# A change to a kernel

A Trainium2 kernel in raw Bass. Each change is traced through the code before it is run; then its result is given, and at the end why.

## The reference

~~~python
import numpy as np
import jax
import jax.numpy as jnp
def _softmax(x, axis=-1):
    return jax.nn.softmax(x, axis=axis)
def _gelu(x):
    return jax.nn.gelu(x, approximate=True)
def _silu(x):
    return jax.nn.silu(x)
def _sigmoid(x):
    return jax.nn.sigmoid(x)
def _layernorm(x, axis=-1, eps=1e-05):
    m = jnp.mean(x, axis=axis, keepdims=True)
    v = jnp.var(x, axis=axis, keepdims=True)
    return (x - m) / jnp.sqrt(v + eps)
def _scatter_add(tgt, idx, src, axis=0):
    return tgt.at[idx].add(src)
def _segment_sum(src, seg, n):
    return jax.ops.segment_sum(src, seg, n)
kernel_name = 'mk_macaron_d1_jaxref_r8_ea3c8a'
def setup_inputs(seed: int=0):
    np.random.seed(seed)
    _w = jnp.asarray
    def _L0_attn_setup():
        import jax, jax.numpy as jnp
        import numpy as np
        B, S, D_MODEL = (2, 256, 128)
        NUM_HEADS, ATTN_DIM = (16, 64)
        key = jax.random.key(seed)
        ks = jax.random.split(key, 9)
        scale = 1.0 / np.sqrt(D_MODEL)
        states = jax.random.normal(ks[0], (B, S, D_MODEL), dtype=jnp.float32)
        Wq = jax.random.normal(ks[1], (D_MODEL, NUM_HEADS * ATTN_DIM), dtype=jnp.float32) * scale
        bq = jnp.zeros((NUM_HEADS * ATTN_DIM,), dtype=jnp.float32)
        Wk = jax.random.normal(ks[2], (D_MODEL, NUM_HEADS * ATTN_DIM), dtype=jnp.float32) * scale
        bk = jnp.zeros((NUM_HEADS * ATTN_DIM,), dtype=jnp.float32)
        Wv = jax.random.normal(ks[3], (D_MODEL, NUM_HEADS * ATTN_DIM), dtype=jnp.float32) * scale
        bv = jnp.zeros((NUM_HEADS * ATTN_DIM,), dtype=jnp.float32)
        Wo = jax.random.normal(ks[4], (NUM_HEADS * ATTN_DIM, D_MODEL), dtype=jnp.float32) * scale
        bo = jnp.zeros((D_MODEL,), dtype=jnp.float32)
        return {'states': states, 'Wq': Wq, 'bq': bq, 'Wk': Wk, 'bk': bk, 'Wv': Wv, 'bv': bv, 'Wo': Wo, 'bo': bo}
    _L0_attn_in = _L0_attn_setup()
    def _L0_ffn_setup():
        import jax, jax.numpy as jnp
        import numpy as np
        B, S, D = (4, 256, 128)
        E = 8
        DFF = 512
        CAP_FACTOR = 1.25
        key = jax.random.key(seed)
        ks = jax.random.split(key, 4)
        std_gate = float(np.sqrt(0.1 / D))
        inputs = jax.random.normal(ks[0], (B, S, D), dtype=jnp.float32)
        gate_w = jax.random.normal(ks[1], (E, D), dtype=jnp.float32) * std_gate
        w1 = jax.random.normal(ks[2], (E, D, DFF), dtype=jnp.float32) * (1.0 / np.sqrt(D))
        b1 = jnp.zeros((E, DFF), dtype=jnp.float32)
        w2 = jax.random.normal(ks[3], (E, DFF, D), dtype=jnp.float32) * (1.0 / np.sqrt(DFF))
        b2 = jnp.zeros((E, D), dtype=jnp.float32)
        return {'inputs': inputs, 'gate_w': gate_w, 'w1': w1, 'b1': b1, 'w2': w2, 'b2': b2}
    _L0_ffn_in = _L0_ffn_setup()
    _d = {'L0_attn_states': _L0_attn_in['states'], 'L0_attn_Wq': _L0_attn_in['Wq'], 'L0_attn_bq': _L0_attn_in['bq'], 'L0_attn_Wk': _L0_attn_in['Wk'], 'L0_attn_bk': _L0_attn_in['bk'], 'L0_attn_Wv': _L0_attn_in['Wv'], 'L0_attn_bv': _L0_attn_in['bv'], 'L0_attn_Wo': _L0_attn_in['Wo'], 'L0_attn_bo': _L0_attn_in['bo'], 'L0_ffn_gate_w': _L0_ffn_in['gate_w'], 'L0_ffn_w1': _L0_ffn_in['w1'], 'L0_ffn_b1': _L0_ffn_in['b1'], 'L0_ffn_w2': _L0_ffn_in['w2'], 'L0_ffn_b2': _L0_ffn_in['b2']}
    _x0 = _d['L0_attn_states']
    _d['L0_attn_states'] = jax.random.normal(jax.random.fold_in(jax.random.key(seed), 1), (4, 512, 128), dtype=_x0.dtype)
    del _x0
    return _d
def reference(L0_attn_states, L0_attn_Wq, L0_attn_bq, L0_attn_Wk, L0_attn_bk, L0_attn_Wv, L0_attn_bv, L0_attn_Wo, L0_attn_bo, L0_ffn_gate_w, L0_ffn_w1, L0_ffn_b1, L0_ffn_w2, L0_ffn_b2):
    def _L0_attn_ref(states, Wq, bq, Wk, bk, Wv, bv, Wo, bo):
        import jax, jax.numpy as jnp
        import numpy as np
        B, S, D_MODEL = (2, 256, 128)
        NUM_HEADS, ATTN_DIM = (16, 64)
        b, s, _ = states.shape
        h, d = (NUM_HEADS, ATTN_DIM)
        def proj(W, bias):
            y = jnp.tanh(states @ W + bias)
            return y.reshape(b, s, h, d).transpose(0, 2, 1, 3)
        q, k, v = (proj(Wq, bq), proj(Wk, bk), proj(Wv, bv))
        alpha = jnp.einsum('bhqd,bhkd->bhqk', q, k) / jnp.sqrt(jnp.float32(d))
        causal = jnp.tril(jnp.ones((s, s), dtype=bool))
        alpha = jnp.where(causal, alpha, jnp.finfo(jnp.float32).min)
        alpha = jax.nn.softmax(alpha, axis=-1)
        ctx = jnp.einsum('bhqk,bhkd->bhqd', alpha, v)
        ctx = ctx.transpose(0, 2, 1, 3).reshape(b, s, h * d)
        return jnp.tanh(ctx @ Wo + bo)
    def _L0_ffn_ref(inputs, gate_w, w1, b1, w2, b2):
        import jax, jax.numpy as jnp
        import numpy as np
        B, S, D = (4, 256, 128)
        E = 8
        DFF = 512
        CAP_FACTOR = 1.25
        d_model = inputs.shape[-1]
        tokens = inputs.reshape(-1, d_model)
        T = tokens.shape[0]
        num_experts = gate_w.shape[0]
        capacity = int(np.ceil(CAP_FACTOR * T / num_experts))
        logits = jnp.einsum('td,ed->te', tokens.astype(jnp.float32), gate_w)
        probs = jax.nn.softmax(logits, axis=-1)
        expert_idx = jnp.argmax(probs, axis=-1)
        mask = jax.nn.one_hot(expert_idx, num_experts, dtype=jnp.float32)
        ranks = jnp.cumsum(mask, axis=0) - 1.0
        keep = (ranks < capacity) * mask
        pos = ranks.astype(jnp.int32)
        sec_mask = jax.nn.one_hot(pos, capacity, dtype=jnp.float32) * keep[:, :, None]
        combine_weights = probs[:, :, None] * sec_mask
        dispatch = jnp.einsum('tec,td->ecd', sec_mask, tokens)
        h = jax.nn.relu(jnp.einsum('ecd,edh->ech', dispatch, w1) + b1[:, None, :])
        expert_out = jnp.einsum('ech,ehd->ecd', h, w2) + b2[:, None, :]
        ans = jnp.einsum('tec,ecd->td', combine_weights, expert_out)
        return ans.reshape(inputs.shape)
    x = L0_attn_states
    x = x + 0.5 * _L0_ffn_ref(_layernorm(x, axis=-1), L0_ffn_gate_w, L0_ffn_w1, L0_ffn_b1, L0_ffn_w2, L0_ffn_b2)
    x = x + _L0_attn_ref(_layernorm(x, axis=-1), L0_attn_Wq, L0_attn_bq, L0_attn_Wk, L0_attn_bk, L0_attn_Wv, L0_attn_bv, L0_attn_Wo, L0_attn_bo)
    x = x + 0.5 * _L0_ffn_ref(_layernorm(x, axis=-1), L0_ffn_gate_w, L0_ffn_w1, L0_ffn_b1, L0_ffn_w2, L0_ffn_b2)
    return x
_drawn_inputs = setup_inputs
def setup_inputs(seed=0):
    import zlib
    import numpy as np
    out = dict(_drawn_inputs(seed))
    spreads = {'L0_attn_bq': (0.0, 0.685),
     'L0_attn_bk': (0.0, 0.8),
     'L0_attn_bv': (0.0, 0.1),
     'L0_attn_bo': (0.0, 0.1),
     'L0_ffn_b1': (0.0, 0.509),
     'L0_ffn_b2': (0.0, 0.385)}
    factors = {}
    for name, (base, spread) in spreads.items():
        noise = np.random.default_rng([zlib.crc32(name.encode()), seed]).standard_normal(out[name].shape)
        drawn = base * np.exp(spread * noise) if base else spread * noise
        out[name] = jnp.asarray(drawn.astype(out[name].dtype))
    for name, factor in factors.items():
        out[name] = (out[name] * factor).astype(out[name].dtype)
    return out
~~~

## The kernel

This version passes the check below. Parts that the changes do not touch are left out, as marked.

~~~python
from contextlib import ExitStack
import numpy as np
import concourse.bass as bass
from concourse import mybir
F32 = mybir.dt.float32
F16 = mybir.dt.float16
BF16 = mybir.dt.bfloat16
U32 = mybir.dt.uint32
ALU = mybir.AluOpType
ACT = mybir.ActivationFunctionType
X_AXIS = mybir.AxisListType.X
ABSMAX = bass.bass_isa.ReduceOp.max
P = 128
NTOK = 2048
NT = 16
GT = 4
NG = NT // GT
# ... lines 18 to 24 stand in the diff
DFF = 512
FT = DFF // P
NPAIR = 8
HD = 64
# ... lines 29 to 35 stand in the diff
POOL_LOWS = [(0, 0), (0, 1), (2, 0), (2, 1)]
V_LOWS = [(1, 0), (1, 1)]
X_STATS, X_APPLY, X_TURN = {0: 2, 1: 3}, {0: 1, 1: 2, 2: 3}, {1: 1, 2: 2, 3: 3}
B1_COL, BQ_COL, BK_COL, BO_COL, GW_COL, ROWS = 0, 32, 40, 48, 49, 57
class Steps:
    def __init__(self, eng, sem, base, total):
        self.eng, self.sem, self.base, self.total, self.k = eng, sem, base, total, 0
    def done(self, ins):
        self.k += 1
        ins.then_inc(self.sem, 1)
        self.eng.wait_ge(self.sem, self.base + self.k)
    def end(self):
        assert self.k == self.total, (self.k, self.total)
def macaron(nc, x_d, wq, bq, wk, bk, wv, bv, wo, bo, gate_w, w1, b1, w2, b2, out):
    ctx = ExitStack()
    with ctx:
        def sb(name, shape, dt):
            return ctx.enter_context(nc.sbuf_tensor(name, shape, dt))
        def bank(name):
            return ctx.enter_context(nc.psum_tensor(name, [P, 512], F32))
# ... lines 56 to 69 stand in the diff
        Wf = sb("Wf", [P, 4096], F32)
        WH = sb("WH", [P, 4096], F16)
        WL = sb("WL", [P, 4096], F16)
        bvf = sb("bvf", [P, 1024], F32)
        bvs = sb("bvs", [P, 1024], BF16)
# ... lines 75 to 81 stand in the diff
        lower = sb("lower", [P, P], BF16)
        maskn = sb("maskn", [P, P], BF16)
        pick = sb("pick", [P, E], F32)
        ebase = sb("ebase", [P, E], F32)
        tok = sb("tok", [P, NT], F32)
        number = sb("number", [P, NT], U32)
# ... lines 88 to 105 left out
        pr = sb("pr", [P, NT], F32)
# ... lines 107 to 110 left out
        base = sb("base", [P, NT], F32)
        keep = sb("keep", [P, NT], F32)
        slot = sb("slot", [P, NT], F32)
# ... lines 114 to 124 stand in the diff
        hT = [sb(f"hT{u}", [P, FT, CAP], F32) for u in range(2)]
        Y = [sb(f"Y{u}", [P, 3, P], F32) for u in range(2)]
# ... lines 127 to 138 left out
        CT = sb("CT", [P, NPAIR, GN], F32)
        yT = sb("yT", [P, GN], F32)
# ... lines 141 to 160 stand in the diff
            return S[done], len(lows) * s + lows.index((c, h)) + 1
        def score_bank(h, c):
# ... lines 163 to 221 stand in the diff
            pool.memset(identf[:], 0.0).then_inc(S["pool_const"], 1)
            pool.memset(identb[:], 0.0).then_inc(S["pool_const"], 1)
            pool.memset(onesb[:], 1.0).then_inc(S["pool_const"], 1)
            pool.memset(maskn[:], 0.0).then_inc(S["pool_const"], 1)
            pool.memset(lower[:], 1.0).then_inc(S["pool_const"], 1)
            pool.wait_ge(S["pool_const"], 5)
            for m in (identf, identb):
# ... lines 229 to 232 left out
            pool.affine_select(out=lower[:], in_=lower[:], compare_op=ALU.is_ge, fill=0.0, base=0,
                               pattern=[[1, P]], channel_multiplier=-1)
            pool.iota(pick[:], [[-1, E]], base=E, channel_multiplier=0, allow_small_or_imprecise_dtypes=True)
            pool.iota(ebase[:], [[CAP, E]], base=-1, channel_multiplier=0, allow_small_or_imprecise_dtypes=True)
            pool.iota(tok[:], [[P, NT]], base=SLOTS, channel_multiplier=1, allow_small_or_imprecise_dtypes=True)
            pool.iota(number[:], [[P, NT]], base=0, channel_multiplier=1)
# ... lines 239 to 274 stand in the diff
            def low(dst, src, hi, done):
                pool.tensor_tensor(dst, src, hi, ALU.subtract).then_inc(done, 1)
# ... lines 277 to 289 left out
                    p_low(i - 1, 1 - u)
                    v_low(i - 1, 1 - u)
# ... lines 292 to 305 stand in the diff
                    batch_inv_std(0)
            for b in range(2, NG):
# ... lines 308 to 317 left out
        def _(act):
            act.sem_inc(S["yt"], 1)
            act.sem_inc(S["ct_ready"], 1)
            act.dma_start(rows[B1_COL:B1_COL + 32, :], b1.rearrange("e (t p) -> (e t) p", p=P)).then_inc(S["rows_in"], 16)
            act.dma_start(rows[BQ_COL:BQ_COL + 8, :], bq.rearrange("(r p) -> r p", p=P)).then_inc(S["rows_in"], 16)
            act.dma_start(rows[BK_COL:BK_COL + 8, :], bk.rearrange("(r p) -> r p", p=P)).then_inc(S["rows_in"], 16)
            act.dma_start(rows[BO_COL:BO_COL + 1, :], bo.rearrange("(r p) -> r p", p=P)).then_inc(S["rows_in"], 16)
            act.dma_start(rows[GW_COL:GW_COL + 8, :], gate_w).then_inc(S["rows_in"], 16)
            act.dma_start(b2bc[:], b2.rearrange("e d -> (e d)").partition_broadcast(P)).then_inc(S["b2_in"], 16)
            act.wait_ge(S["rt_ps"], 1)
            act.activation(RT[:], pj0[:, 0:ROWS], ACT.Copy).then_inc(S["rt_ready"], 1)
            for k, w in enumerate((wq, wk, wv)):
# ... lines 330 to 342 stand in the diff
            def exp_logits(n, k0, tiles):
                act.wait_ge(S["dl_ready"], n + 1)
                act.activation(el[:, k0:k0 + tiles], dl[:, k0:k0 + tiles], ACT.Exp).then_inc(S["el_ready"], 1)
            def split_x(g):
                act.wait_ge(S["xa_ps"], g + 1)
                act.activation(XH[:, GN * g:GN * g + GN], tT[:], ACT.Copy).then_inc(S["x_hi"], 1)
# ... lines 349 to 355 left out
            for k in range(3):
                if k == 0:
                    act.wait_ge(S["bv_zero"], 1)
                act.dma_start(bvf[32 * k:32 * k + 1, :], bv.rearrange("(a n) -> a n", a=1)).then_inc(S["bv_in"], 16)
# ... lines 360 to 362 left out
            def tanh_qk(i, r):
# ... lines 364 to 367 left out
                act.activation(Tq[u][:], pj0[:], ACT.Tanh, bias=RT[:, BQ_COL + r:BQ_COL + r + 1], scale=unscale).then_inc(S["tq"], 1)
                act.wait_ge(S["k_ps"], i + 1)
                act.activation(Tk[u][:], pj1[:], ACT.Tanh, bias=RT[:, BK_COL + r:BK_COL + r + 1], scale=unscale).then_inc(S["tk"], 1)
            def tanh_v(i, u):
# ... lines 372 to 374 left out
                act.activation(Tv[u][:], pj0[:], ACT.Tanh, scale=unscale).then_inc(S["tv"], 1)
# ... lines 376 to 381 left out
            def exps(s, u, c):
                a, n, _ = CHUNKS[c]
                for h in range(2):
# ... lines 385 to 387 left out
                    act.activation(Pf[u][h][:, a:a + n], score_bank(h, c)[:, 0:n], ACT.Exp, scale=0.125,
                                   bias=pshift[:]).then_inc(S["exp_done"], 1)
            def copy_ct(t, r):
                act.wait_ge(S["ct_ps"], t + 1)
                act.activation(CT[:, r, :], tT[:], ACT.Copy).then_inc(S["ct_ready"], 1)
            def out_tanh(b, ps):
                act.wait_ge(S["wo_ps"], b + 1)
                act.activation(yT[:], ps[:], ACT.Tanh, bias=RT[:, BO_COL:BO_COL + 1]).then_inc(S["yt"], 1)
# ... lines 396 to 427 left out
        def _(pe):
            mm = nc.tensor.matmul
            def transpose_group(src, ps, done):
                for t in range(GT):
                    last = nc.tensor.transpose(ps[:, P * t:P * t + P], src[:, t, 0:P], identf[:])
                last.then_inc(done, 1)
            def logits(g, at, ps, done):
                for t in range(GT):
                    o = E * (GT * at + t)
                    last = mm(ps[:, o:o + E], xT[:, P * (GT * g + t):P * (GT * g + t) + P], RT[:, GW_COL:GW_COL + E],
                              start=True, stop=True)
                if done:
                    last.then_inc(S["logit_ps"], 1)
            def rank_tokens(n, k0, tiles, ps):
                pe.wait_ge(S["mask_ready"], n + 1)
                mm(ps[:, 0:tiles * E], lower[:], mask[:, k0:k0 + tiles, :].rearrange("p t e -> p (t e)"), start=True, stop=False)
                for t in range(tiles - 1):
                    mm(ps[:, E * (t + 1):tiles * E].rearrange("p (t e) -> p t e", e=E), onesb[:],
                       mask[:, k0 + t:k0 + t + 1, :].broadcast_to([P, tiles - 1 - t, E]), start=False, stop=t == tiles - 2)
                for t in range(tiles):
# ... lines 448 to 490 stand in the diff
            pe.wait_ge(S["rt_ready"], 1)
            lbank, rbank = (pj0, cx, sc[2]), (pj1, sc[3], tT)
            def turn_first(g):
                pe.wait_ge(S["xn_ready"], g + 1)
                if g >= 2:
                    pe.wait_ge(S["xt_ready"], g - 1)
                transpose_group(XN[:, GT * g:GT * g + GT], sc[g % 2], S["xt_ps"])
            def first_logits(g, k):
                t0, tiles = FIRST[k]
# ... lines 500 to 513 left out
            def norm_x(g):
                pe.wait_ge(S["xa_ready"], g + 1)
                if g:
                    pe.wait_ge(S["x_lo"], g)
# ... lines 518 to 522 left out
            def qk(i, b, r):
                first = isinstance(i, int) and i == 0
                if r == 0:
                    pe.wait_ge(S["x_lo"], b + 1)
                if not first:
                    pe.wait_ge(S["tv"], i)
                for w, ps, done in ((0, pj0, "q_ps"), (1, pj1, "k_ps")):
                    if w and not first:
                        pe.wait_ge(S["tk"], i)
                    if w and r == 0 and not first:
                        pe.wait_ge(S["rank_read"], NS + b - 1)
                    for t, (wl, xl) in enumerate(TERMS):
                        last = mm(ps[:], wpart(w, wl, r), (XL if xl else XH)[:, bass.ds(GN * b, GN)],
                                  start=t == 0, stop=t == 2)
                    last.then_inc(S[done], 1)
            def v(i, b, r):
                pe.wait_ge(S["tq"], i + 1)
                for t in range(GT):
# ... lines 541 to 543 left out
                    last = mm(o, onesb[:], bvs[:, P * r:P * r + P], start=False, stop=True)
                last.then_inc(S["v_ps"], 1)
            def scores(s, u, c, bank_read=None):
                first = isinstance(s, int) and s == 0
# ... lines 548 to 562 left out
                for h in range(2):
                    for kt in kts:
                        o = KOFF[kt] - a
                        last = mm(score_bank(h, c)[:, o:o + P], identb[:], maskn[:], start=False, stop=kt == kts[-1])
                    last.then_inc(S["s_ps"], 1)
            def context(c, u, h):
# ... lines 569 to 575 left out
                for qt in range(GT):
                    o = (HD + 1) * qt
                    for kt in range(qt + 1):
# ... lines 579 to 581 left out
                        last = mm(cx[:, o:o + HD + 1], Pl[u][h][:, a:a + P], Vh[u][:, kt, h, :], start=False, stop=kt == qt)
                last.then_inc(S["ctx_ps"], 1)
# ... lines 584 to 589 left out
            def project_out(b, ps, first=0, end=NPAIR):
                tt_free(NPAIR * b + end)
                for r in range(first, end):
                    last = mm(ps[:], Wf[:, 3072 + P * r:3072 + P * r + P], CT[:, r, :], start=r == 0, stop=r == NPAIR - 1)
                if end == NPAIR:
                    last.then_inc(S["wo_ps"], 1)
            def turn_out(b):
                pe.wait_ge(S["yt"], b + 2)
                for t in range(GT):
                    last = nc.tensor.transpose(tT[:, P * t:P * t + P], yT[:, P * t:P * t + P], identf[:])
# ... lines 600 to 606 stand in the diff
            def rank_batch(b, ps):
                rank_tokens(NS + b, 0, GT, ps)
# ... lines 609 to 638 left out
            pe.wait_ge(S["w_split"], E)
            pe.wait_ge(S["bv_ready"], 8)
# ... lines 641 to 657 left out
            pe.wait_ge(S["rank_read"], NS + NG - 1)
# ... lines 659 to 672 left out
        def _(dve):
            cnt = {"ln": 0}
            def ln_stats(n, first_tile, k0, tiles):
                s = Steps(dve, S["stat_step"], 2 * n, 2)
                dve.memset(spare[:], 0.0)
                for t in range(tiles):
                    last = dve.bn_stats(st[:, k0 + t, :], X[:, bass.ds(first_tile + t, 1), :].rearrange("p a d -> p (a d)"))
                s.done(last)
                dve.memset(spare[:], 0.0)
                for t in range(k0, k0 + tiles):
                    last = dve.bn_aggr(mv[:, t, :], st[:, t, :])
                s.done(last)
                a = slice(k0, k0 + tiles)
                dve.tensor_scalar(ve[:, a], mv[:, a, 1], EPS, None, ALU.add).then_inc(S["var_ready"], 1)
# ... lines 687 to 695 left out
            def ln_apply(dst, first_tile, k0, tiles, done):
                for t in range(tiles):
                    xt = X[:, bass.ds(first_tile + t, 1), :].rearrange("p a d -> p (a d)")
                    last = dve.tensor_scalar(dst[:, t, 0:P], xt, mv[:, k0 + t, 0:1], rstd[:, k0 + t:k0 + t + 1],
                                             ALU.subtract, ALU.mult)
                last.then_inc(done, 1)
# ... lines 702 to 713 left out
            def place(s, n, first_tile, k0, tiles, ps):
                a = slice(k0, k0 + tiles)
                every = lambda v: v[:].unsqueeze(1).broadcast_to([P, tiles, E])
                tiles_at = bass.ds(first_tile, tiles)
# ... lines 718 to 720 left out
                s.done(dve.tensor_tensor(pos[:, a], ps[:, 0:tiles * E].rearrange("p (t e) -> p t e", e=E), every(carry), ALU.add))
                dve.tensor_reduce(base[:, a], bases[:, a], X_AXIS, ALU.add)
                dve.tensor_tensor(carry[:], carry[:], ps[:, tiles * E:(tiles + 1) * E], ALU.add).then_inc(S["rank_read"], 1)
                s.done(dve.tensor_tensor(ranks[:, a], pos[:, a], mask[:, a], ALU.mult))
                s.done(dve.tensor_reduce(rank[:, a], ranks[:, a], X_AXIS, ALU.add))
                dve.tensor_scalar(keep[:, a], rank[:, a], float(CAP), None, ALU.is_le)
# ... lines 727 to 788 stand in the diff
                ln_stats(k, FIRST[k][0], *FIRST[k])
            def first_apply(k):
                t0, tiles = FIRST[k]
                ln_scale(k, t0, tiles)
                for t in range(t0, t0 + tiles, GT):
                    ln_apply(XN[:, t:t + GT], t, t, GT, S["xn_ready"])
# ... lines 795 to 797 left out
            def first_place(k):
                place(steps[k], k, FIRST[k][0], *FIRST[k], (pj1, sc[3], tT)[k])
            first_stats(0)
            first_stats(1)
            first_apply(0)
            first_stats(2)
# ... lines 804 to 810 stand in the diff
            first_choose(1)
            first_place(1)
# ... lines 813 to 815 left out
            dve.wait_ge(S["w_in"], 64)
            s = Steps(dve, S["wscale"], 0, 8)
# ... lines 818 to 820 left out
            dve.tensor_tensor(am[:, 0:1], am[:, 0:1], am[:, 7:8], ALU.max).then_inc(S["amax"], 1)
            dve.wait_ge(S["amax_all"], 1)
# ... lines 823 to 828 left out
            dve.wait_ge(S["b2_in"], 16)
            experts(0)
            dve.wait_ge(S["bv_in"], 48)
            dve.wait_ge(S["bvs_zero"], 1)
            s = Steps(dve, S["bv_ready"], 0, 8)
# ... lines 834 to 838 left out
            s.done(dve.tensor_copy(bvs[0:32, :], bvt[0:32, :]))
            s.done(dve.tensor_copy(bvs[32:64, :], bvu[32:64, :]))
# ... lines 841 to 848 stand in the diff
                if g:
                    dve.wait_ge(S["xa_ps"], g)
                ln_apply(xa, GT * g, 0, GT, S["xa_ready"])
            def x_low(g):
                dve.wait_ge(S["x_hi"], g + 1)
                dve.tensor_tensor(XL[:, GN * g:GN * g + GN], tT[:], XH[:, GN * g:GN * g + GN], ALU.subtract).then_inc(S["x_lo"], 1)
# ... lines 855 to 871 left out
            def normalise(c, u, h):
# ... lines 873 to 878 left out
                dve.tensor_tensor(cn[u][:, :, HD * h:HD * h + HD], heads[:, :, 0:HD],
                                  rden[h][:].unsqueeze(2).broadcast_to([P, GT, HD]), ALU.mult).then_inc(S["ctxn"], 1)
# ... lines 881 to 897 left out
            def add_out(b):
                dve.wait_ge(S["yt_ps"], b + 1)
                xg = X[:, bass.ds(GT * b, GT), :]
                dve.tensor_tensor(xg, xg, tT[:].rearrange("p (t d) -> p t d", d=P), ALU.add).then_inc(S["x_added"], 1)
# ... lines 902 to 910 stand in the diff
                        x_low(X_TURN[r])
                    if r in X_APPLY:
# ... lines 913 to 936 left out
            norm_batch(NG, NG - 1)
            s = Steps(dve, S["route_step"], ROUTE_STEPS * (NS + NG - 1), ROUTE_STEPS)
# ... lines 939 to 946 stand in the diff
    import concourse.bacc as bacc
# ... lines 948 to 958 left out
~~~

## The check

Each version is built for the chip and then run in the instruction-level simulator with its race detector on. The run must end, and the outputs must be finite and agree with the reference within bounds. A version can fail by a data race, a semaphore race, a deadlock, NaN or inf, wrong values, a read of memory that it has not written, or a refusal by the build. The simulator fills memory that was never written with NaN and refuses most reads of bytes that still belong to an earlier tile. The race detector takes semaphore waits and drains, with what follows from them, as order. Queue order serves between TensorE's matmuls and transposes, except in the row-tile case below; on another engine it does not order a compute instruction's write after an earlier compute instruction's read, whatever the distance. It also counts as data races, when nothing orders them, two engines on one PSUM bank and 32-partition quadrant, reads included; two matmuls from different row tiles of one tiling mode into one bank and quadrant; and two Pool instructions in which different Q7 cores both read or both write the same 16 partitions, the cores being counted from each operand's start partition. A wait on an engine's compute instruction covers its earlier compute instructions. Most reads of SBUF or PSUM bytes last written under another tensor's name are refused, padding included.

## Change 1, to the kernel above

~~~diff
--- before.py
+++ after.py
@@ -18,7 +18,9 @@
 GN = GT * P
 FIRST = ((0, 4), (4, 4), (8, 8))
 NS = len(FIRST)
-ROW = P + 1
+NUM, WT, RES, ROW = P, P + 1, P + 2, 2 * P + 2
+HEAD = RES
+NXE = 4
 E = 8
 CAP = 320
 SLOTS = E * CAP
@@ -29,7 +31,7 @@
 EPS = 1e-5
 NEG = -30000.0
 LN_PSHIFT = float(np.log(16.0))
-ROUTE_STEPS = 13
+ROUTE_STEPS = 12
 KOFF = [0, 512, 1024, 896]
 CHUNKS = [(0, 512, [0]), (512, 512, [1, 3]), (1024, 256, [2])]
 ORDER = [(c, h) for c in range(3) for h in range(2)]
@@ -56,14 +58,14 @@
         def sem(name):
             return ctx.enter_context(nc.semaphore(name))
         disp = [nc.dram_tensor(f"disp{k}", [SLOTS + NTOK, ROW], F32, kind="Internal").ap() for k in range(2)]
-        ytok = [nc.dram_tensor(f"ytok{k}", [NTOK + SLOTS, P], F32, kind="Internal").ap() for k in range(2)]
+        xmid = nc.dram_tensor("xmid", [NTOK + SLOTS, P], F32, kind="Internal").ap()
         x_v = x_d.rearrange("b s d -> (b s) d").rearrange("(t p) d -> p t d", p=P)
         out_v = out.rearrange("b s d -> (b s) d").rearrange("(t p) d -> p t d", p=P)
-        y_v = [y[0:NTOK, :].rearrange("(t p) d -> p t d", p=P) for y in ytok]
-        X = sb("X", [P, NT, P], F32)
+        out_rows = out.rearrange("b s d -> (b s) d")
+        xmid_v = xmid[0:NTOK, :].rearrange("(t p) d -> p t d", p=P)
         XN = sb("XN", [P, NT, ROW], F32)
+        X = XN[:, :, RES:ROW]
         xa = sb("xa", [P, GT, P], F32)
-        G = sb("G", [P, NT, P], F32)
         xT = sb("xT", [P, NT * P], F32)
         XH = sb("XH", [P, NT * P], F16)
         XL = sb("XL", [P, NT * P], F16)
@@ -75,7 +77,7 @@
         b2bc = sb("b2bc", [P, E * P], F32)
         rows = sb("rows", [ROWS, P], F32)
         RT = sb("RT", [P, ROWS], F32)
-        empty = sb("empty", [P, SLOTS // P, ROW], F32)
+        empty = sb("empty", [P, SLOTS // P, HEAD], F32)
         identf = sb("identf", [P, P], F32)
         identb = sb("identb", [P, P], BF16)
         onesb = sb("onesb", [P, P], BF16)
@@ -114,11 +116,8 @@
         sd = sb("sd", [P, NT], F32)
         sk = sb("sk", [P, NT], F32)
         carry = sb("carry", [P, E], F32)
-        wts = sb("wts", [P, NT], F32)
         idx = sb("idx", [P, NT], U32)
-        XE = [sb(f"XE{u}", [P, 3, ROW], F32) for u in range(2)]
-        nxt = [sb(f"nxt{u}", [P, 3], U32) for u in range(2)]
-        who = [sb(f"who{u}", [P, 3], U32) for u in range(2)]
+        XE = [sb(f"XE{v}", [P, 3, ROW], F32) for v in range(NXE)]
         W1 = [sb(f"W1_{u}", [P, DFF], F32) for u in range(2)]
         W2 = [sb(f"W2_{u}", [P, FT, P], F32) for u in range(2)]
         xeT = sb("xeT", [P, CAP], F32)
@@ -141,20 +140,23 @@
         sc = [bank(f"sc{i}") for i in range(4)]
         pj0, pj1, cx, tT = bank("pj0"), bank("pj1"), bank("cx"), bank("tT")
         hbank = sc
-        names = """w_in rows_in b2_in bv_in slots_empty consts bvs_zero bv_zero pool_const rt_ps rt_ready
+        names = """w_in rows_in b2_in bv_in slots_empty rows_kept consts bvs_zero bv_zero pool_const rt_ps rt_ready
             carry0 stat_step scale_step var_ready rs_pow xn_ready xa_ready xa_ps xt_ps xt_ready
             logit_ps dl_ready el_ready mask_ready rank_ps rank_read route_step idx_ready scattered
-            w1_in0 w1_in1 w2_in0 w2_in1 xe_in0 xe_in1 xe_ps xe_ready h_ps h_ready y_ps y_ready y_sc0 y_sc1
-            kept combined passed amax amax_all wscale bv_ready w_split w_ready
+            w1_in0 w1_in1 w2_in0 w2_in1 xe_ps xe_ready h_ps h_ready y_ps y_bias y_ready y_sc0 y_sc1
+            passed amax amax_all wscale bv_ready w_split w_ready
             q_ps k_ps v_ps tq tk tv v_hi v_lo
             s_ps exp_done p_hi p_lo_v p_lo_p ctx_ps rden_ready ctxn ct_ps ct_ready wo_ps yt yt_ps x_added
-            x_hi x_lo out_done""".split()
+            x_hi x_lo""".split()
         S = {n: sem(n) for n in names}
         w1_in, w2_in = [S["w1_in0"], S["w1_in1"]], [S["w2_in0"], S["w2_in1"]]
-        xe_in, y_sc = [S["xe_in0"], S["xe_in1"]], [S["y_sc0"], S["y_sc1"]]
+        y_sc = [S["y_sc0"], S["y_sc1"]]
+        xe_in = [sem(f"xe_in{v}") for v in range(NXE)]
         half = lambda h: slice(HD * h, HD * h + HD)
         gsem = [sem(f"gathered{g}") for g in range(NG)]
         x_in = [sem(f"x_in{k}") for k in range(NS)]
+        def scattered_by(n):
+            return y_sc[n % 2], 48 * (n // 2 + 1)
         block = ctx.enter_context(nc.Block())
         def low_part(s, h, c):
             done, lows = ("p_lo_p", POOL_LOWS) if (c, h) in POOL_LOWS else ("p_lo_v", V_LOWS)
@@ -163,59 +165,54 @@
             return sc[2 * h + (c == 1)]
         @block.sync
         def _(sp):
-            def load_w1(e, u):
-                sp.dma_start(W1[u][:], w1[bass.ds(e, 1), :, :].rearrange("a d f -> (a d) f")).then_inc(w1_in[u], 16)
-            def load_w2(e, u):
-                sp.dma_start(W2[u][:], w2[bass.ds(e, 1), :, :].rearrange("a (t p) d -> p (a t) d", p=P)).then_inc(w2_in[u], 16)
-            def load_tokens(e, u, phase):
-                d = disp[phase]
-                sp.dma_start(XE[u][:, 0:2, :], d[bass.ds(e * CAP, 2 * P), :].rearrange("(p j) d -> p j d", j=2)).then_inc(xe_in[u], 16)
-                sp.dma_start(XE[u][0:CAP - 2 * P, 2, :], d[bass.ds(e * CAP + 2 * P, CAP - 2 * P), :]).then_inc(xe_in[u], 16)
+            def load_w1(e):
+                sp.dma_start(W1[e % 2][:], w1[e, :, :]).then_inc(w1_in[e % 2], 16)
+            def load_w2(e):
+                sp.dma_start(W2[e % 2][:], w2[e, :, :].rearrange("(t p) d -> p t d", p=P)).then_inc(w2_in[e % 2], 16)
+            def load_tokens(e, phase):
+                d, v = disp[phase], e % NXE
+                sp.dma_start(XE[v][:, 0:2, :], d[e * CAP:e * CAP + 2 * P, :].rearrange("(p j) d -> p j d", j=2)).then_inc(xe_in[v], 16)
+                sp.dma_start(XE[v][0:CAP - 2 * P, 2, :], d[e * CAP + 2 * P:(e + 1) * CAP, :]).then_inc(xe_in[v], 16)
             def fill(phase):
-                sp.dma_start(disp[phase][0:SLOTS, :].rearrange("(p j) d -> p j d", p=P), empty[:]).then_inc(S["slots_empty"], 16)
-                sp.dma_start(ytok[phase][0:NTOK, :].rearrange("(p j) d -> p j d", p=P), empty[:, 0:NT, 0:P]).then_inc(S["slots_empty"], 16)
+                sp.dma_start(disp[phase][0:SLOTS, 0:HEAD].rearrange("(p j) d -> p j d", p=P), empty[:]).then_inc(S["slots_empty"], 16)
             for k, (t0, tiles) in enumerate(FIRST):
                 sp.dma_start(X[:, t0:t0 + tiles, :], x_v[:, t0:t0 + tiles, :]).then_inc(x_in[k], 16)
+            sp.wait_ge(S["consts"], 2)
+            fill(0)
             for phase in range(2):
+                n0 = E * phase
                 if phase:
                     sp.wait_ge(S["y_ps"], E)
-                else:
-                    sp.wait_ge(S["consts"], 2)
-                    fill(0)
-                for u in range(2):
-                    load_w1(u, u)
-                    load_w2(u, u)
+                for e in range(2):
+                    load_w1(e)
+                    load_w2(e)
                 if phase:
                     fill(1)
+                    for g in range(NG):
+                        sp.wait_ge(S["x_added"], g + 1)
+                        sp.dma_start(out_v[:, GT * g:GT * g + GT, :], X[:, GT * g:GT * g + GT, :]).then_inc(S["rows_kept"], 16)
+                else:
+                    for k in range(NS):
+                        sp.wait_ge(x_in[k], 16)
+                    sp.dma_start(xmid_v, X[:]).then_inc(S["rows_kept"], 16)
                 sp.wait_ge(S["scattered"], 16 * NT * (phase + 1))
-                load_tokens(0, 0, phase)
-                load_tokens(1, 1, phase)
-                n0 = E * phase
-                def first_layer(e, u):
-                    sp.wait_ge(S["xe_ready"], n0 + e + 1)
-                    load_tokens(e + 2, u, phase)
-                    sp.wait_ge(S["h_ps"], FT * (n0 + e + 1))
-                    load_w1(e + 2, u)
-                def second_layer(e, u):
-                    sp.wait_ge(S["y_ps"], n0 + e + 1)
-                    load_w2(e + 2, u)
-                first_layer(0, 0)
-                with sp.Fori(0, E // 2 - 2) as ee:
-                    first_layer(2 * ee + 1, 1)
-                    second_layer(2 * ee, 0)
-                    first_layer(2 * ee + 2, 0)
-                    second_layer(2 * ee + 1, 1)
-                first_layer(E - 3, 1)
-                second_layer(E - 4, 0)
-                second_layer(E - 3, 1)
-                for u in range(2):
-                    sp.wait_ge(y_sc[u], 48 * (E // 2) * (phase + 1))
-                for g in range(NG):
-                    sp.dma_start(G[:, GT * g:GT * g + GT, :], y_v[phase][:, GT * g:GT * g + GT, :]).then_inc(gsem[g], 16)
-            with sp.Fori(0, NG) as g:
-                sp.wait_ge(S["combined"], NG + 1 + g)
-                sp.dma_start(out_v[:, bass.ds(GT * g, GT), :], X[:, bass.ds(GT * g, GT), :]).then_inc(S["out_done"], 16)
-            sp.wait_ge(S["out_done"], 16 * NG)
+                for e in range(NXE):
+                    load_tokens(e, phase)
+                for e in range(E):
+                    if e + 2 < E:
+                        sp.wait_ge(S["h_ps"], FT * (n0 + e + 1))
+                        load_w1(e + 2)
+                    if 1 <= e < E - 1:
+                        sp.wait_ge(S["y_ps"], n0 + e)
+                        load_w2(e + 1)
+                    if e >= 2 and e + 2 < E:
+                        sp.wait_ge(*scattered_by(n0 + e - 2))
+                        load_tokens(e + 2, phase)
+                for e in range(E - 2, E):
+                    sp.wait_ge(*scattered_by(n0 + e))
+                if not phase:
+                    for g in range(NG):
+                        sp.dma_start(X[:, GT * g:GT * g + GT, :], xmid_v[:, GT * g:GT * g + GT, :]).then_inc(gsem[g], 16)
         @block.gpsimd
         def _(pool):
             pool.memset(mhalf[:], -0.5)
@@ -239,36 +236,37 @@
             pool.memset(pshift[:], LN_PSHIFT).then_inc(S["consts"], 1)
             pool.memset(empty[:], 0.0).then_inc(S["pool_const"], 1)
             pool.wait_ge(S["pool_const"], 6)
-            pool.iota(empty[:, :, P:ROW].bitcast(U32), [[1, SLOTS // P], [1, 1]], base=NTOK,
+            pool.iota(empty[:, :, NUM:WT].bitcast(U32), [[1, SLOTS // P], [1, 1]], base=NTOK,
                       channel_multiplier=SLOTS // P).then_inc(S["consts"], 1)
             def inv_std(n, k0, tiles):
                 a = slice(k0, k0 + tiles)
                 pool.wait_ge(S["var_ready"], n + 1)
                 pool.tensor_tensor(r0[:, a], ve[:, a], mhalf[:, a], ALU.pow).then_inc(S["rs_pow"], 1)
-            def dispatch(n, phase, k0, tiles):
+            def dispatch(n, phase, first_tile, k0, tiles):
                 pool.wait_ge(S["idx_ready"], n + 1)
                 pool.sem_inc(S["passed"], 1)
-                for t in range(k0, k0 + tiles):
-                    pool.indirect_dma_start(disp[phase], bass.IndirectOffsetOnAxis(ap=idx[:, t:t + 1], axis=0),
-                                            XN[:, t, :], None).then_inc(S["scattered"], 16)
+                for t in range(tiles):
+                    pool.indirect_dma_start(disp[phase], bass.IndirectOffsetOnAxis(ap=idx[:, k0 + t:k0 + t + 1], axis=0),
+                                            XN[:, first_tile + t, :], None).then_inc(S["scattered"], 16)
             def experts(phase):
-                with pool.Fori(0, E // 2) as ee:
-                    for u in range(2):
-                        pool.wait_ge(S["y_ready"], E * phase + 2 * ee + u + 1)
-                        pool.sem_inc(S["passed"], 1)
-                        for j in range(3):
-                            m = min(P, CAP - P * j)
-                            pool.indirect_dma_start(ytok[phase], bass.IndirectOffsetOnAxis(ap=who[u][0:m, j:j + 1], axis=0),
-                                                    Y[u][0:m, j, :], None).then_inc(y_sc[u], 16)
+                rows, kept = ((xmid, 16), (out_rows, 16 * (NG + 1)))[phase]
+                pool.wait_ge(S["rows_kept"], kept)
+                for e in range(E):
+                    pool.wait_ge(S["y_ready"], E * phase + e + 1)
+                    for j in range(3):
+                        m = min(P, CAP - P * j)
+                        pool.indirect_dma_start(rows, bass.IndirectOffsetOnAxis(ap=XE[e % NXE][0:m, j, NUM:WT].bitcast(U32), axis=0),
+                                                Y[e % 2][0:m, j, :], None, bounds_check=(NTOK + SLOTS, NTOK)[phase] - 1,
+                                                oob_is_err=False).then_inc(y_sc[e % 2], 16)
             for k, (t0, tiles) in enumerate(FIRST):
                 inv_std(k, t0, tiles)
             pool.memset(bvf[:], 0.0).then_inc(S["bv_zero"], 1)
             pool.memset(bvs[:], 0.0).then_inc(S["bvs_zero"], 1)
             for u in range(2):
                 pool.memset(Vh[u][:, :, :, HD:HD + 1], 1.0)
-            pool.wait_ge(S["slots_empty"], 32)
+            pool.wait_ge(S["slots_empty"], 16)
             for k, (t0, tiles) in enumerate(FIRST):
-                dispatch(k, 0, t0, tiles)
+                dispatch(k, 0, t0, t0, tiles)
             pool.wait_ge(S["amax"], 1)
             pool.partition_all_reduce(am[:, 1:2], am[:, 0:1], P, ABSMAX).then_inc(S["amax_all"], 1)
             experts(0)
@@ -292,14 +290,14 @@
             def batch_inv_std(b):
                 inv_std(NS + NG + b, 0, GT)
             def batch_dispatch(b):
-                dispatch(NS + b, 1, 0, GT)
+                dispatch(NS + b, 1, GT * b, 0, GT)
             inv_std(NS, 0, GT)
             inv_std(NS + 1, 0, GT)
             for r in range(NPAIR):
                 step(0, r, score=r > 0)
                 if r in X_STATS:
                     inv_std(NS + X_STATS[r], 0, GT)
-            pool.wait_ge(S["slots_empty"], 64)
+            pool.wait_ge(S["slots_empty"], 32)
             for r in range(NPAIR):
                 step(1, r)
                 if r == 4:
@@ -330,13 +328,11 @@
                 act.dma_start(Wf[:, 1024 * k:1024 * (k + 1)], w).then_inc(S["w_in"], 16)
             act.dma_start(Wf[:, 3072:4096].rearrange("p (r d) -> p r d", d=P), wo.rearrange("(r p) d -> p r d", p=P)).then_inc(S["w_in"], 16)
             def experts(phase):
-                with act.Fori(0, E // 2) as ee:
-                    for u in range(2):
-                        for ft in range(FT):
-                            k = FT * (2 * ee + u) + ft
-                            act.wait_ge(S["h_ps"], FT * E * phase + k + 1)
-                            act.activation(hT[u][:, ft, :], hbank[ft][:, 0:CAP], ACT.Relu,
-                                           bias=RT[:, bass.ds(B1_COL + k, 1)]).then_inc(S["h_ready"], 1)
+                for k in range(FT * E):
+                    e, ft = divmod(k, FT)
+                    act.wait_ge(S["h_ps"], FT * E * phase + k + 1)
+                    act.activation(hT[e % 2][:, ft, :], hbank[ft][:, 0:CAP], ACT.Relu,
+                                   bias=RT[:, B1_COL + k:B1_COL + k + 1]).then_inc(S["h_ready"], 1)
             def copy_xt(n, g, ps):
                 act.wait_ge(S["xt_ps"], n + 1)
                 act.activation(xT[:, GN * g:GN * g + GN], ps[:], ACT.Copy).then_inc(S["xt_ready"], 1)
@@ -448,43 +444,42 @@
                     last = mm(ps[:, tiles * E:(tiles + 1) * E], onesb[:], mask[:, k0 + t, :], start=t == 0, stop=t == tiles - 1)
                 last.then_inc(S["rank_ps"], 1)
             def experts(phase):
-                def tokens(n, u, cnt):
-                    pe.wait_ge(xe_in[u], 32 * (cnt + 1))
-                    nc.tensor.transpose(tT[:, 0:P], XE[u][:, 0, 0:P], identf[:])
-                    nc.tensor.transpose(tT[:, P:2 * P], XE[u][:, 1, 0:P], identf[:])
+                n0, loads = E * phase, E // 2 * phase
+                def tokens(e):
+                    v = e % NXE
+                    pe.wait_ge(xe_in[v], 32 * (E // NXE * phase + e // NXE + 1))
+                    nc.tensor.transpose(tT[:, 0:P], XE[v][:, 0, 0:P], identf[:])
+                    nc.tensor.transpose(tT[:, P:2 * P], XE[v][:, 1, 0:P], identf[:])
                     m = CAP - 2 * P
-                    nc.tensor.transpose(tT[:, 2 * P:CAP], XE[u][0:m, 2, 0:P], identf[0:m, 0:m]).then_inc(S["xe_ps"], 1)
-                def hidden(n, u, cnt, first=False):
-                    pe.wait_ge(w1_in[u], 16 * (cnt + 1))
-                    pe.wait_ge(S["xe_ready"], n + 1)
+                    nc.tensor.transpose(tT[:, 2 * P:CAP], XE[v][0:m, 2, 0:P], identf[0:m, 0:m]).then_inc(S["xe_ps"], 1)
+                def hidden(e):
+                    pe.wait_ge(w1_in[e % 2], 16 * (loads + e // 2 + 1))
+                    pe.wait_ge(S["xe_ready"], n0 + e + 1)
                     for ft in range(FT):
-                        if not first:
-                            pe.wait_ge(S["h_ready"], FT * (n - 1) + ft + 1)
-                        mm(hbank[ft][:, 0:CAP], W1[u][:, P * ft:P * ft + P], xeT[:], start=True, stop=True).then_inc(S["h_ps"], 1)
-                def outputs(n, u, cnt):
-                    pe.wait_ge(w2_in[u], 16 * (cnt + 1))
-                    ybank = (pj0, pj1)[u]
+                        if e:
+                            pe.wait_ge(S["h_ready"], FT * (n0 + e - 1) + ft + 1)
+                        mm(hbank[ft][:, 0:CAP], W1[e % 2][:, P * ft:P * ft + P], xeT[:], start=True, stop=True).then_inc(S["h_ps"], 1)
+                def outputs(e):
+                    pe.wait_ge(w2_in[e % 2], 16 * (loads + e // 2 + 1))
+                    if e >= 2:
+                        pe.wait_ge(S["y_bias"], n0 + e - 1)
+                    ybank = (pj0, pj1)[e % 2]
                     for j, m in enumerate((P, P, CAP - 2 * P)):
                         for ft in range(FT):
                             if j == 0:
-                                pe.wait_ge(S["h_ready"], FT * n + ft + 1)
-                            last = mm(ybank[0:m, P * j:P * j + P], hT[u][:, ft, P * j:P * j + m], W2[u][:, ft, :],
+                                pe.wait_ge(S["h_ready"], FT * (n0 + e) + ft + 1)
+                            last = mm(ybank[0:m, P * j:P * j + P], hT[e % 2][:, ft, P * j:P * j + m], W2[e % 2][:, ft, :],
                                       start=ft == 0, stop=ft == FT - 1)
                     last.then_inc(S["y_ps"], 1)
-                n0, c0 = E * phase, E // 2 * phase
-                tokens(n0, 0, c0)
-                hidden(n0, 0, c0, first=True)
-                tokens(n0 + 1, 1, c0)
-                with pe.Fori(0, E // 2 - 1) as ee:
-                    for u in range(2):
-                        n = n0 + 2 * ee + u
-                        hidden(n + 1, 1 - u, c0 + ee + u)
-                        tokens(n + 2, u, c0 + ee + 1)
-                        outputs(n, u, c0 + ee)
-                hidden(n0 + E - 1, 1, c0 + E // 2 - 1)
-                outputs(n0 + E - 2, 0, c0 + E // 2 - 1)
-                pe.wait_ge(S["y_ready"], n0 + E - 2)
-                outputs(n0 + E - 1, 1, c0 + E // 2 - 1)
+                tokens(0)
+                hidden(0)
+                tokens(1)
+                for e in range(E):
+                    if e + 1 < E:
+                        hidden(e + 1)
+                    if e + 2 < E:
+                        tokens(e + 2)
+                    outputs(e)
             pe.wait_ge(S["consts"], 1)
             pe.wait_ge(S["rows_in"], 80)
             nc.tensor.transpose(pj0[:, 0:ROWS], rows[:], identf[0:ROWS, 0:ROWS]).then_inc(S["rt_ps"], 1)
@@ -600,7 +595,7 @@
                 last.then_inc(S["yt_ps"], 1)
             def turn_batch(b):
                 pe.wait_ge(S["xn_ready"], NG + b + 1)
-                transpose_group(XN, tT, S["xt_ps"])
+                transpose_group(XN[:, GT * b:GT * b + GT], tT, S["xt_ps"])
             def route_logits(b, ps):
                 pe.wait_ge(S["xt_ready"], NG + b + 1)
                 logits(0, 0, ps, True)
@@ -727,62 +722,47 @@
                 s.done(dve.tensor_tensor(slot[:, a], rank[:, a], base[:, a], ALU.add))
                 s.done(dve.tensor_tensor(sd[:, a], slot[:, a], tok[:, tiles_at], ALU.subtract))
                 s.done(dve.tensor_tensor(sk[:, a], sd[:, a], keep[:, a], ALU.mult))
-                dve.tensor_tensor(idx[:, a], sk[:, a], tok[:, tiles_at], ALU.add).then_inc(S["idx_ready"], 1)
+                dve.tensor_tensor(idx[:, a], sk[:, a], tok[:, tiles_at], ALU.add)
                 dve.wait_ge(S["el_ready"], n + 1)
                 s.done(dve.tensor_reduce(se[:, a], el[:, a], X_AXIS, ALU.add))
                 s.done(dve.reciprocal(pr[:, a], se[:, a]))
-                s.done(dve.scalar_tensor_tensor(wts[:, tiles_at], pr[:, a], 0.5, keep[:, a], ALU.mult, ALU.mult))
+                dve.scalar_tensor_tensor(XN[:, tiles_at, WT], pr[:, a], 0.5, keep[:, a], ALU.mult, ALU.mult).then_inc(S["idx_ready"], 1)
                 s.end()
             def experts(phase):
-                m = CAP - 2 * P
-                def tokens(n, u, cnt):
-                    dve.wait_ge(xe_in[u], 32 * (cnt + 1))
-                    dve.tensor_copy(nxt[u][:, 0:2], XE[u][:, 0:2, P:ROW].rearrange("p j a -> p (j a)").bitcast(U32))
-                    dve.tensor_copy(nxt[u][0:m, 2:3], XE[u][0:m, 2, P:ROW].bitcast(U32))
-                    dve.wait_ge(S["xe_ps"], n + 1)
+                m, n0 = CAP - 2 * P, E * phase
+                def tokens(e):
+                    dve.wait_ge(S["xe_ps"], n0 + e + 1)
                     dve.tensor_copy(xeT[:], tT[:, 0:CAP]).then_inc(S["xe_ready"], 1)
-                def keep_numbers(n, u, cnt):
-                    dve.wait_ge(S["xe_ready"], n + 1)
-                    if not (isinstance(cnt, int) and cnt == 0):
-                        dve.wait_ge(y_sc[u], 48 * cnt)
-                    dve.tensor_copy(who[u][:, 0:2], nxt[u][:, 0:2])
-                    dve.tensor_copy(who[u][0:m, 2:3], nxt[u][0:m, 2:3]).then_inc(S["kept"], 1)
-                def outputs(n, e, u):
+                def outputs(e):
+                    n, u, v = n0 + e, e % 2, e % NXE
                     yb = (pj0, pj1)[u]
+                    bias = b2bc[:, P * e:P * e + P]
                     dve.wait_ge(S["y_ps"], n + 1)
-                    bias = b2bc[:, bass.ds(P * e, P)]
+                    if n >= 2:
+                        dve.wait_ge(*scattered_by(n - 2))
                     dve.tensor_tensor(Y[u][:, 0:2, :], yb[:, 0:2 * P].rearrange("p (j d) -> p j d", j=2),
                                       bias.unsqueeze(1).broadcast_to([P, 2, P]), ALU.add)
-                    dve.tensor_tensor(Y[u][0:m, 2, :], yb[0:m, 2 * P:3 * P], b2bc[0:m, bass.ds(P * e, P)],
-                                      ALU.add).then_inc(S["y_ready"], 1)
+                    dve.tensor_tensor(Y[u][0:m, 2, :], yb[0:m, 2 * P:3 * P], b2bc[0:m, P * e:P * e + P],
+                                      ALU.add).then_inc(S["y_bias"], 1)
+                    dve.wait_ge(S["y_bias"], n + 1)
+                    for j, k in enumerate((P, P, m)):
+                        last = dve.scalar_tensor_tensor(Y[u][0:k, j, :], Y[u][0:k, j, :], XE[v][0:k, j, WT:RES],
+                                                        XE[v][0:k, j, RES:ROW], ALU.mult, ALU.add)
+                    last.then_inc(S["y_ready"], 1)
                 def split_weights(e):
-                    part = bass.ds(512 * e, 512)
+                    part = slice(512 * e, 512 * e + 512)
                     dve.tensor_scalar(WH[:, part], Wf[:, part], am[:, 4:5], None, ALU.mult).then_inc(S["w_ready"], 1)
                     dve.wait_ge(S["w_ready"], e + 1)
                     dve.scalar_tensor_tensor(WL[:, part], Wf[:, part], am[:, 4:5], WH[:, part], ALU.mult,
                                              ALU.subtract).then_inc(S["w_split"], 1)
-                n0, c0 = E * phase, E // 2 * phase
-                tokens(n0, 0, c0)
-                tokens(n0 + 1, 1, c0)
-                def pair(ee, last):
-                    for u in range(2):
-                        e = 2 * ee + u
-                        keep_numbers(n0 + e, u, c0 + ee)
-                        if not last:
-                            dve.wait_ge(S["kept"], n0 + e + 1)
-                            tokens(n0 + e + 2, u, c0 + ee + 1)
-                        if phase == 0:
-                            split_weights(e)
-                        outputs(n0 + e, e, u)
-                pair(0, False)
-                with dve.Fori(1, E // 2 - 1) as ee:
-                    pair(ee, False)
-                pair(E // 2 - 1, True)
-            def combine(phase, g):
-                dve.wait_ge(gsem[g], 16 * (phase + 1))
-                for t in range(GT * g, GT * g + GT):
-                    last = dve.scalar_tensor_tensor(X[:, t, :], G[:, t, :], wts[:, t:t + 1], X[:, t, :], ALU.mult, ALU.add)
-                last.then_inc(S["combined"], 1)
+                tokens(0)
+                tokens(1)
+                for e in range(E):
+                    if e + 2 < E:
+                        tokens(e + 2)
+                    if phase == 0:
+                        split_weights(e)
+                    outputs(e)
             dve.memset(carry[:], 0.0).then_inc(S["carry0"], 1)
             def first_stats(k):
                 dve.wait_ge(x_in[k], 16)
@@ -804,7 +784,7 @@
             first_apply(1)
             dve.wait_ge(S["consts"], 2)
             dve.wait_ge(S["carry0"], 1)
-            dve.tensor_copy(XN[:, :, P:ROW].rearrange("p t a -> p (t a)").bitcast(U32), number[:])
+            dve.tensor_copy(XN[:, :, NUM].bitcast(U32), number[:])
             first_choose(0)
             first_apply(2)
             first_place(0)
@@ -841,8 +821,7 @@
             s.done(dve.tensor_copy(bvs[64:96, :], bvr[64:96, :]))
             s.end()
             def x_stats(g):
-                combine(0, g)
-                dve.wait_ge(S["combined"], g + 1)
+                dve.wait_ge(gsem[g], 16)
                 ln_stats(NS + g, GT * g, 0, GT)
             def x_apply(g):
                 ln_scale(NS + g, 0, GT)
@@ -902,9 +881,7 @@
                 dve.wait_ge(S["x_added"], b + 1)
             def norm_batch(n, g):
                 ln_scale(NS + NG - 1 + n, 0, GT)
-                dve.wait_ge(S["scattered"], 16 * (NT + GT * g))
-                dve.tensor_copy(XN[:, 0:GT, P:ROW].rearrange("p t a -> p (t a)").bitcast(U32), number[:, bass.ds(GT * g, GT)])
-                ln_apply(XN, GT * g, 0, GT, S["xn_ready"])
+                ln_apply(XN[:, GT * g:GT * g + GT], GT * g, 0, GT, S["xn_ready"])
             for r in range(NPAIR):
                 def between():
                     if r in X_TURN:
@@ -939,8 +916,6 @@
             choose(s, NS + NG - 1, 0, GT, sc[1])
             batch_place(NG - 1, s, sc[3])
             experts(1)
-            for g in range(NG):
-                combine(1, g)
 _INS = ["L0_attn_states", "L0_attn_Wq", "L0_attn_bq", "L0_attn_Wk", "L0_attn_bk", "L0_attn_Wv", "L0_attn_bv",
         "L0_attn_Wo", "L0_attn_bo", "L0_ffn_gate_w", "L0_ffn_w1", "L0_ffn_b1", "L0_ffn_w2", "L0_ffn_b2"]
 def kernel(**inputs):
~~~

### Trace

1. Hunks in order.
- Constants: `ROW` 129 to 258, with `NUM`=128, `WT`=129, `RES`=130, `HEAD`=130, `NXE`=4.
- `ROUTE_STEPS` 13 to 12.
- DRAM: `ytok` goes, `xmid` [4608,128] comes; `disp` rows widen to 258.
- SBUF: `X` becomes columns 130..257 of `XN`; `G`, `wts`, `nxt`, `who` go; `empty` is [P,20,130]; four `XE` of [P,3,258].
- Semaphores: `rows_kept`, `y_bias`, four `xe_in` added; `kept`, `combined`, `out_done` removed; `scattered_by(n)` added.
- SP: expert loops unrolled; `fill` writes `HEAD` columns; `X` is saved to `xmid` or `out`; `X` is reloaded after phase 0.
- Pool: `dispatch` takes `first_tile`; `experts` scatters by the number inside `XE`, with bounds.
- ACT and PE: experts unrolled; `outputs` waits on `y_bias`; `turn_batch` reads its own tiles.
- DVE: weight written into `XN`, residual added in `outputs`, `combine` removed, number copied once.

2. Space. `XN` grows 8256 B and `XE` 9288 B, `empty` 80 B; `X` and `G` free 16384 B and `wts` 64 B, with small buffers besides. Net growth is about 1.1 KiB. The total cannot be formed with lines left out.

3. Step count. `place` loses one `s.done`, the one on `wts`; its replacement increments `idx_ready`. 13-1=12 matches. Is `idx` complete when Pool reads it? The increment is now on the later `scalar_tensor_tensor(XN[:, tiles_at, WT], ...)`, and a wait on it covers the earlier `idx` write. `pr` and `keep` are covered by preceding `s.done` calls.

4. Number and weight in `XN`. The single copy to `XN[:, :, NUM].bitcast(U32)` covers 16 tiles, and no later printed line writes column 128. `ln_apply` writes columns 0..127 only and X stays in 130..257. Batch b of phase 1 uses tiles 4b..4b+3, so `first_tile = GT * b` in `batch_dispatch` agrees. The old `scattered` wait guarded shared tiles 0..3; now phase 0's scatter is ordered ahead by SP's `wait_ge(S["scattered"], 256)`, then the reload, then DVE's `wait_ge(gsem[g], 16)`.

5. `XE` slots. Experts 0..3 load into slots 0..3. At SP e=2, `wait_ge(*scattered_by(n0))` precedes `load_tokens(4)` into slot 0; at e=5 scatter 3 precedes load 7. PE waits 32 for the first load of a slot, 64 for the second, 96 and 128 in phase 1. DVE no longer waits on `xe_in`; its `xe_ps` wait follows PE's transposes, which followed `xe_in`. That chain orders the loads before DVE's reads and Pool's index reads.

6. Can `y_sc` be met by another expert's increments? Scatter n on `y_sc[n%2]` is issued after `y_ready` n+1, and DVE waits `scattered_by(n - 2)` before it. Targets are 48, 96, 144, 192 in phase 0 and on to 384. Only one expert's group is in flight per semaphore, so each target means completion.

7. `Y` and banks. `y_bias` n+1 follows both bias adds, and DVE waits for it before the in-place multiply-add. PE `outputs(2)` waits `y_bias` 1, so pj0 is read out; `outputs(7)` waits 6 in phase 0. The multiply-add reads no PSUM, and operands start at partition 0, so no quadrant mismatch arises.

8. Progress and reloads. PE order is tokens 0, hidden 0, tokens 1, then hidden(e+1), tokens(e+2), outputs(e). SP at e=2 needs `h_ps` 12, `y_ps` 2 and scatter 0, none of which needs load 4. At e=5 it needs `h_ps` 24, `y_ps` 5 and scatter 3; hidden(6) needs W1 and the tokens loaded at e=4. At e=6 `y_ps` 6 precedes W2 of expert 7. No cycle appears. `xeT` rewriting for e+2 waits on transposes issued after hidden(e+1).

9. Saved rows. Phase 0: `xmid_v` is stored from `X`, `rows_kept` 16, then scatters replace kept tokens; dropped tokens keep x. Phase 1: four stores after `x_added` bring 80, which equals 16*(NG+1). `passed` is no longer incremented in `experts`; any waits on it stand in lines left out.

10. Empty slots. `fill` is `disp[phase][0:SLOTS, 0:HEAD]`: 2560 rows, columns 0..129 only. Dispatch writes full 258-column rows, but only for kept tokens, at most 2048 of them; dropped ones go to rows from 2560 on. So at least 512 rows below 2560 have columns 130..257 written by nobody, in each `disp`. Before the change the fill covered all 129 columns.

11. Is that region read? `load_tokens` moves `d[e * CAP:e * CAP + 2 * P, :]` and the remaining 64 rows, all 258 columns. Eight experts cover rows 0..2559, so every empty row's unwritten 512 bytes are read from DRAM in phase 0, whatever the schedule. `disp` is `kind="Internal"`, and no other printed line writes it.

12. Does it go on into arithmetic? `dve.scalar_tensor_tensor(Y[u][0:k, j, :], Y[u][0:k, j, :], XE[v][0:k, j, WT:RES], XE[v][0:k, j, RES:ROW], ALU.mult, ALU.add)` reads those columns in all k partitions. The weight is 0, but the residual is added, so NaN fill makes Y NaN in those rows.

13. Does it reach the result? An empty row's number is NTOK plus slot, so phase 0 sends it to `xmid` rows 2048 and up, which `xmid_v` never reads; phase 1's bound 2047 drops it. The final numbers would be right. The check, however, names a read of memory not written as a failure in itself, and the harmless destination does not undo the read.

14. Forecast. Ordering, counts and addressing hold as printed. The certain fault is the read of columns 130..257 of empty `disp` rows, first met by phase 0's token loads and then by the residual add, where the same fault could instead be reported as NaN on the way. The remaining doubt is whether the simulator tracks Internal DRAM this way; if it did not, the outputs would agree.

Verdict before the run: it reads memory that it has not written, or goes out of bounds (chance of passing: 27 in 100).

### Result

The version produced NaN or inf.

~~~text
NonfiniteError: disp0 has 3456 nan elements, 5.232558139534884%
~~~

## Trying a fix

Steps 10 and 11 found this. In `disp0`, 3456 is 27 empty rows of 128 columns, within 256 × 258 = 66048 loaded elements (5.2326%). The repair zeroes `RES:ROW` from the zero columns of `empty`, without widening it, and counts both DMAs in each phase.

~~~diff
--- before.py
+++ after.py
@@ -176,4 +176,5 @@
             def fill(phase):
                 sp.dma_start(disp[phase][0:SLOTS, 0:HEAD].rearrange("(p j) d -> p j d", p=P), empty[:]).then_inc(S["slots_empty"], 16)
+                sp.dma_start(disp[phase][0:SLOTS, RES:ROW].rearrange("(p j) d -> p j d", p=P), empty[:, :, 0:NUM]).then_inc(S["slots_empty"], 16)
             for k, (t0, tiles) in enumerate(FIRST):
                 sp.dma_start(X[:, t0:t0 + tiles, :], x_v[:, t0:t0 + tiles, :]).then_inc(x_in[k], 16)
@@ -265,5 +266,5 @@
             for u in range(2):
                 pool.memset(Vh[u][:, :, :, HD:HD + 1], 1.0)
-            pool.wait_ge(S["slots_empty"], 16)
+            pool.wait_ge(S["slots_empty"], 32)
             for k, (t0, tiles) in enumerate(FIRST):
                 dispatch(k, 0, t0, t0, tiles)
@@ -298,5 +299,5 @@
                 if r in X_STATS:
                     inv_std(NS + X_STATS[r], 0, GT)
-            pool.wait_ge(S["slots_empty"], 32)
+            pool.wait_ge(S["slots_empty"], 64)
             for r in range(NPAIR):
                 step(1, r)
~~~

Columns 0..129 and 130..257 now cover every row below `SLOTS`; waits of 32 and 64 count two and four DMAs before either dispatch. SBUF does not grow. The main risk is a hidden race: phase 1 reuses `idx[:, 0:GT]`, while the change removed the `scattered` wait from `norm_batch`. Left-out lines may still order that reuse, so a pass is somewhat more likely than not. Chance of passing: 60 in 100.

The patched version failed with a data race.

~~~text
RaceCondition: Single-core race (core 0)
WRITE(idx) without proper synchronization with prior op READ(idx) that updates scattered to 272, but this WRITE only waited on scattered >= 256.
Prior Instruction I-549 :  PL DMACopy out=[dt.float32@disp1_set:[[258, 4608], [1, 258]]] in=[dt.float32@XN_set:[[4128, 128], [1, 258]], dt.uint32@idx_set:[[16, 128], [1, 1]], R[Pool_last_index_547]] queue=qPoolDynamic mode=Copy oob_is_err=True cce_op=AluOpType.bypass single_packet=False ant_dge_precooked=False  update:S[scattered]+=16
Current Instruction I-7897 : DVE TensorTensor wait:S[route_step]>=58 out=[dt.uint32@idx_set:[[16, 128], [1, 4]]] in=[dt.float32@sk_set:[[16, 128], [1, 4]], dt.float32@tok_set+4:[[16, 128], [1, 4]]] op=AluOpType.add 
~~~

### A second try, on top of the first

The first fault is gone; the race it hid now shows. I-549, batch 0's first phase 1 scatter, brings `scattered` to 16 × 17 = 272 after phase 0's 256. I-7897 waits for `route_step` 58: with 12 steps per place, base 48 is n = 4, so this is batch 1 writing `idx[:, 0:GT]`, which that DMA may still read. `XN` tiles became separate per batch, but `idx` columns stayed shared. The change removed `dve.wait_ge(S["scattered"], 16 * (NT + GT * g))` from `norm_batch`, which had also ordered `idx`. Batch g needs every earlier scatter complete before its `place`; for g = 1 that is 320. Restoring only the wait where it stood supplies 256, 320, 384 and 448, while the number copy stays removed.

~~~diff
--- before.py
+++ after.py
@@ -883,4 +883,5 @@
             def norm_batch(n, g):
                 ln_scale(NS + NG - 1 + n, 0, GT)
+                dve.wait_ge(S["scattered"], 16 * (NT + GT * g))
                 ln_apply(XN[:, GT * g:GT * g + GT], GT * g, 0, GT, S["xn_ready"])
             for r in range(NPAIR):
~~~

Batch g cannot reach its logits and `place` before `norm_batch` raises `xn_ready`, so all earlier DMAs have finished reading `idx` by then. The wait has the count and position of the passing kernel and depends only on earlier dispatches, so a new deadlock is unlikely. It costs no space. What remains is a later fault in phase 1's stores or scatters to `out`. Chance of passing: 83 in 100.

The patched version passed the check.

The pass confirms that both repairs together satisfy the check, though not on a chip, where the patched version was not run. The patch cures both faults for the check. The wait stands earlier than it must: it holds `ln_apply` and the logits behind earlier scatters, though only the `idx` write in `place` needs it. "12 steps per place" is false: `ROUTE_STEPS` covers `choose` and `place` together.

## Why change 1 failed

The rule is the checker's: bytes of Internal DRAM that nothing wrote are NaN, and loading them fails, wherever the rows go later. In the passing kernel `ROW` was `P + 1`, `empty` had all `ROW` columns, and the residual was not in `disp`, so the fill covered whole rows.

By the code a chip keeps right outputs: empty rows stay separate, go to `xmid` rows from 2048, and in phase 1 exceed the bound 2047 (not run).

The second fault has its own rule: an indirect DMA reads its offsets as well as its data, so a rewrite of the offsets needs a wait on that DMA's completion. An earlier semaphore count does not cover it.

On a chip. Only the checker objects to this; by the code and the pages no harm to the result on a chip follows (not run).

The trace in hindsight. The forecast was right about the fault: steps 10 and 11 decided it, and the message reports it as NaN, the form step 14 kept as its alternative. The stop came at the load from `disp0`, so the residual add of step 12 was not needed for it. The 512 empty rows and the `y_sc` targets 48 to 384 recount correctly.

One gap: step 4 says the old `scattered` wait "guarded shared tiles 0..3". It also came before each later batch's rewrite of `idx[:, 0:GT]`, which the scatters read. The run after the first try showed that nothing else ordered it, left-out lines included, so step 14's "Ordering, counts and addressing hold as printed" claimed too much. Step 9 left `passed` to unprinted lines; the patched version passed with it unchanged. The first result settles the doubt in step 14: unwritten Internal DRAM is tracked as NaN.

To carry over. When a change widens the rows of a DRAM buffer that is prefilled and then partly overwritten by a scatter, check that the prefill covers every column that the later whole-row load reads. Check too that the waits on the fill count each fill DMA. Before removing a wait because one buffer is no longer shared, list every other buffer it protected, the offsets of an indirect DMA included.
